# A change to a kernel

A Trainium2 kernel in raw Bass. Each change is traced through the code before it is run; then its result is given, and at the end why.

## The inputs

From the reference program:

~~~python
kernel_name = 'mk_recurrent_d2_jaxref_r8_09fd78'
~~~

The reference program's inputs, by name, type and shape:

~~~text
L0_attn_x: float32 [8, 256, 256]
L0_attn_Wq: float32 [256, 256]
L0_attn_Wk: float32 [256, 64]
L0_attn_Wv: float32 [256, 64]
L0_attn_Wo: float32 [256, 256]
L0_ffn_norm_w: float32 [256]
L0_ffn_gate_w: float32 [16, 256]
L0_ffn_gate_b: float32 [16]
L0_ffn_w1: float32 [16, 512, 256]
L0_ffn_b1: float32 [16, 512]
L0_ffn_w2: float32 [16, 256, 256]
L0_ffn_b2: float32 [16, 256]
L1_attn_wq: float32 [256, 256]
L1_attn_wk: float32 [256, 256]
L1_attn_wv: float32 [256, 256]
L1_attn_wo: float32 [256, 256]
L1_ffn_wq_gate: int32 [704, 256]
L1_ffn_s_gate: float32 [704]
L1_ffn_wq_up: int32 [704, 256]
L1_ffn_s_up: float32 [704]
L1_ffn_wq_down: int32 [256, 704]
L1_ffn_s_down: float32 [256]
~~~

## The kernel

This version passes the check below. Parts that the changes do not touch are left out, as marked.

~~~python
from contextlib import ExitStack
import numpy as np
import concourse.bass as bass
from concourse import mybir
ALU = mybir.AluOpType
ACT = mybir.ActivationFunctionType
AX = mybir.AxisListType
F32 = mybir.dt.float32
F32R = mybir.dt.float32r
BF16 = mybir.dt.bfloat16
I32 = mybir.dt.int32
U32 = mybir.dt.uint32
P = 128
B, T, D = 8, 256, 256
QT = T // P
KC = D // P
NT = B * QT
H0, G0, HD0 = 32, 8, 8
H1, HD1 = 16, 16
E, TOPK, I = 16, 4, 256
BLOCKS = NT * TOPK + E - 1
BPB = 12
HID = 704
HC = (HID + P - 1) // P
ROWS = [min(P, HID - c * P) for c in range(HC)]
EPS = 1e-5
BIG = float(2.0 ** 100)
ALPHA, LIMIT = 1.702, 7.0
NOT_A_LOGIT = -3.0e38
CHOSEN = 3.0e38
def build(nc, a, out):
    tokens = nc.dram_tensor("expert_tokens", [BLOCKS * P, 1], U32).ap()
    t_rows = nc.dram_tensor("normed_rows", [NT * P, D], F32).ap()
    y_rows = nc.dram_tensor("expert_rows", [BLOCKS * P, D], F32).ap()
    s_rows = nc.dram_tensor("attention_rows", [(NT + QT) * P, D], F32).ap()
    with ExitStack() as ctx:
        def sb(name, shape, dt=F32):
            return ctx.enter_context(nc.sbuf_tensor(name, shape, dt))
# ... lines 39 to 55 left out
        m["bank"] = [ctx.enter_context(nc.psum_tensor(f"bank{i}", [P, 512], F32)) for i in range(8)]
# ... lines 57 to 59 left out
def sems(nc, ctx, names):
    return {n: ctx.enter_context(nc.semaphore(n)) for n in names}
# ... lines 62 to 64 left out
    def then(self, ins):
        self.n += 1
        ins.then_inc(self.sem, 1)
        return ins
    def wait(self):
        self.eng.wait_ge(self.sem, self.base + self.n)
    def link(self, ins):
        self.then(ins)
        self.wait()
RSQRT_STEPS = 14
# ... lines 75 to 77 left out
    for _ in range(4):
# ... lines 79 to 81 left out
def route(nc, a, m, tokens, t_rows):
    x, mr, bank = m["x"], m["mean_rstd"], m["bank"]
    CH = 4
    with ExitStack() as ctx:
        def sb(name, shape, dt=F32):
            return ctx.enter_context(nc.sbuf_tensor(name, shape, dt))
# ... lines 88 to 120 left out
        before = sb("before", [P, P], BF16)
# ... lines 122 to 164 left out
        def _(pool):
            pool.memset(zeros[:], 0).then_inc(s["pool_set"], 1)
        @block.tensor
        def _(pe):
            pe.wait_ge(s["consts_in"], 16 * CONSTS)
            with pe.Fori(0, B) as b:
                pe.wait_ge(s["t_made"], 1 + QT * b + QT)
                for k in range(KC):
                    for i in range(QT):
                        ins = pe.transpose(bank[0][:, (k * QT + i) * P:(k * QT + i + 1) * P],
                                           t[:, i, k * P:(k + 1) * P], m["ident"][:])
                ins.then_inc(s["t_turned"], 1)
                pe.wait_ge(s["t_cols"], 1 + b + 1)
                pe.wait_ge(s["logits"], 1 + b)
                for i in range(QT):
                    for k in range(KC):
                        ins = pe.matmul(bank[1][:, i * E:(i + 1) * E], tT[:, k, i * P:(i + 1) * P],
                                        gate_w[:, k, :], start=(k == 0), stop=(k == KC - 1))
                ins.then_inc(s["logit_psum"], 1)
            pe.wait_ge(s["mask_bf"], 1)
            pe.matmul(bank[2][:, 0:NT * E], before[:], mk_bf[:].rearrange("p n e -> p (n e)"), start=True, stop=True)
            pe.matmul(bank[3][:, 0:NT * E], ones[:], mk_bf[:].rearrange("p n e -> p (n e)"),
                      start=True, stop=True).then_inc(s["counted"], 1)
        @block.scalar
        def _(act):
            with act.Fori(0, B) as b:
                act.wait_ge(s["t_turned"], 1 + b + 1)
                act.activation(tT[:].rearrange("p k t -> p (k t)"), bank[0][:], ACT.Copy).then_inc(s["t_cols"], 1)
            act.wait_ge(s["exp_in"], 1)
            act.activation(ex[:], ex[:], ACT.Exp).then_inc(s["exp_out"], 1)
# ... lines 195 to 283 left out
CONSTS = 13
def weave(attention, other, steps):
    tick, attending, beside = 0, True, True
    while attending or beside:
        if attending:
            attending = next(attention, "end") != "end"
        for _ in range(steps.get(tick, 0) if attending else 1):
            beside = beside and next(other, "end") != "end"
        tick += 1
def batches(eng, batch):
    batch(0, 0, 0, 0)
    with eng.Fori(1, B - 1) as b:
        batch(b, b * BPB - BPB, b * (BPB // 2) - BPB // 2, BPB)
    done = (B - 2) * BPB
    batch(B - 1, done, done // 2, BLOCKS - done)
def layer0(nc, a, m, tokens, t_rows, y_rows, s_rows):
    x, mr, bank = m["x"], m["mean_rstd"], m["bank"]
    S, C, MISC, HB, TB, YB = bank[0:2], bank[2:4], bank[4], bank[5], bank[6], bank[7]
    RING = bank[0:4]
    HJ = H0 // 4
    QKV = D + 2 * G0 * HD0
    ROT = D + G0 * HD0
    ROW_FILLS, KEY_FILLS = 3 * HJ, 3 * G0
    EXPERTS_AT = {1: 1, 2: 3, 3: 4, 33: 4, 66: 1, 67: 2, 68: 2, 69: 2,
                  **{t: 1 for t in range(10, 33, 2)}, **{t: 1 for t in range(35, 66, 2)}}
    with ExitStack() as ctx:
        def sb(name, shape, dt=F32):
            return ctx.enter_context(nc.sbuf_tensor(name, shape, dt))
        counts = ("xn_made xn_turned xn_cols qkv_psum rot v_made stacked q_turned q_cols k_turned k_cols "
                          "row_scores row_max max_turned max_rows shift_even shift_odd key_scores probs ctx_psum ctx_out "
                          "ctx_turned ctx_norm norm_steps s_psum s_made s_stored "
                          "picked rows_turned rows_cols hidden gate_in lin_in tanh_done lin_scaled mid acted "
                          "act_turned act_cols y_psum y_made y_stored").split()
# ... lines 317 to 326 left out
        xnT = sb("xnT", [P, KC, T])
        t1 = sb("rot_a", [P, ROT])
        t2 = sb("rot_b", [P, ROT])
        qT = sb("qT", [P, HJ, T], F32R)
        kT = sb("kT", [P, 2, 4, T], F32R)
# ... lines 332 to 369 left out
            def batch(b, first, pairs, blocks):
                def attention():
                    def send_shift(g):
                        sp.wait_ge(s["key_scores"], 1 + KEY_FILLS * b + 3 * max(g - 1, 0))
                        if g == 0:
                            sp.wait_ge(s["max_rows"], 1 + 2 * b + 2)
                        sp.dma_start(m["shift"][0:1, g % 2, :, :].bitcast(F32),
                                     nmaxT[4 * g:4 * g + 4, :].bitcast(F32)).then_inc(shift_in[g % 2], 16)
                    for _ in range(33):
                        yield
                    send_shift(0)
                    send_shift(1)
                    yield
                    for g in range(G0):
                        if 1 <= g < G0 - 1:
                            send_shift(g + 1)
                        for _ in range(4):
                            yield
                    for _ in range(4):
                        yield
                    sp.wait_ge(s["s_made"], 1 + b + 1)
                    sp.dma_start(s_rows.rearrange("(n p) d -> p n d", p=P)[:, bass.ds(b * QT, QT), :],
                                 s_sb[:]).then_inc(s["s_stored"], 16)
                    yield
                def experts():
                    yield
                    for k in range(blocks + 1 if blocks else 0):
                        if k < blocks:
                            yield
                        if k >= 1:
                            yield
                        if k < blocks:
                            yield
                        if k >= 1:
                            sp.wait_ge(s["y_made"], 1 + first + k)
                            sp.dma_start(y_rows[bass.ds((first + k - 1) * P, P), :], y[:]).then_inc(s["y_stored"], 16)
                            yield
                weave(attention(), experts(), EXPERTS_AT)
# ... lines 408 to 431 left out
            def batch(first, pairs, blocks, ahead):
                for k in range(blocks):
                    if k + 2 < blocks + ahead:
                        pool.wait_ge(s["rows_turned"], 1 + (first + k) + 1)
                        pool.wait_ge(gathered[k % 2], 16 * (pairs + k // 2 + 1))
                        gather(first + k + 2, k % 2)
# ... lines 438 to 693 left out
        def _(dve):
            V = nc.vector
# ... lines 696 to 711 left out
            STEPS = 5 * QT + 4
# ... lines 713 to 833 left out
                weave(attention(), experts(), EXPERTS_AT)
                assert c.n == STEPS, c.n
            batches(dve, batch)
def layer1(nc, a, m, y_rows, s_rows, out):
    x, mr, bank = m["x"], m["mean_rstd"], m["bank"]
    S, C, MISC, HB, TB, YB = bank[0:2], bank[2:4], bank[4], bank[5], bank[6], bank[7]
    PAIRS, GROUPS = H1 // 2, H1 // 4
    HEAD_AT = 20
    FFN_AT = {4: 1, 5: 1, 6: 1, 12: 1, 18: 1, 24: 1, 26: 1, 27: 1, 38: 1}
    ROW_FILLS, KEY_FILLS = GROUPS + PAIRS, 3 * GROUPS
    CHOICES = QT * TOPK
    with ExitStack() as ctx:
        def sb(name, shape, dt=F32):
            return ctx.enter_context(nc.sbuf_tensor(name, shape, dt))
        counts = ("s_in picked1 head_steps steps1 f_made f_tanh x_made xn_made1 xn_turned1 xn_cols1 qk_psum v_psum "
                          "v_cols stacked1 q_turned1 q_cols1 k_turned1 k_low k_high row_scores1 row_max1 max_turned1 "
                          "max_rows1 shift_even1 shift_odd1 key_scores1 probs1 ctx_psum1 ctx_out1 ctx_turned1 ctx_norm1 "
                          "cx_turned cx_cols s_psum1 s_made1 "
                          "hid_psum hid_tanh hid_mid hid_made down_psum down_made out_tanh out_mid out_made stored").split()
        s = sems(nc, ctx, ["attn_in", "ffn_in", "prep", "rows_in1"] + counts)
        shift_in = [s["shift_even1"], s["shift_odd1"]]
        w_qkv = sb("w_qkv1", [P, KC, 3 * D])
        w_o = sb("w_o1", [P, KC, D])
        raw = sb("raw", [P, KC, HID], I32)
        w_gate = sb("w_gate1", [P, KC, HID])
        w_up = sb("w_up1", [P, KC, HID])
        w_down = sb("w_down1", [P, HC, D])
        s_gate = sb("s_gate", [P, HC])
        s_up = sb("s_up", [P, HC])
        s_both = sb("s_both", [P, HC])
        s_down = sb("s_down", [P, D])
        s0 = sb("s0", [P, QT, D])
# ... lines 866 to 876 left out
        xnT = sb("xnT1", [P, KC, T])
        qs = sb("qs1", [P, QT, 4 * D])
        ks = sb("ks1", [P, QT, 4 * D])
        qT = sb("qT1", [P, PAIRS, T], F32R)
        kT = sb("kT1", [P, PAIRS, 2, T], F32R)
# ... lines 882 to 888 left out
        cx = sb("cx1", [P, QT, D])
        cxT = sb("cxT1", [P, KC, T])
        s1 = sb("s1", [P, QT, D])
        htanh = sb("htanh", [P, T])
        hmid = sb("hmid", [P, T])
        hid = sb("hid", [P, 2, T])
        down = sb("down", [P, QT, D])
# ... lines 896 to 899 left out
        def _(sp):
            for name in counts:
                sp.sem_inc(s[name], 1)
            sp.dma_start(w_qkv[:], a["wqkv1"].rearrange("(c p) n -> p c n", p=P)).then_inc(s["attn_in"], 16)
            sp.dma_start(w_o[:], a["wo1"].rearrange("(c p) n -> p c n", p=P)).then_inc(s["attn_in"], 16)
            full = HID // P
            for name, dst in (("s_gate", s_gate), ("s_up", s_up)):
                sp.dma_start(dst[:, 0:full], a[name]).then_inc(s["ffn_in"], 16)
                sp.dma_start(dst[0:ROWS[-1], full:], a[name + "_rest"]).then_inc(s["ffn_in"], 16)
            sp.dma_start(s_down[:], a["s_down"].partition_broadcast(P)).then_inc(s["ffn_in"], 16)
            sp.dma_start(raw[:], a["w_gate"].rearrange("(c p) n -> p c n", p=P)).then_inc(s["ffn_in"], 16)
            sp.wait_ge(s["prep"], 3)
            sp.dma_start(raw[:], a["w_up"].rearrange("(c p) n -> p c n", p=P)).then_inc(s["ffn_in"], 16)
            sp.wait_ge(s["prep"], 4)
            rd = raw[:].rearrange("p c n -> p (c n)")
            for c in range(HC - 1):
                sp.dma_start(rd[:, c * D:(c + 1) * D], a["w_down"][c * P:(c + 1) * P, :]).then_inc(s["ffn_in"], 16)
            sp.wait_ge(s["prep"], 5)
            sp.dma_start(rd[0:ROWS[-1], 0:D], a["w_down"][(HC - 1) * P:, :]).then_inc(s["ffn_in"], 16)
            sv = s_rows.rearrange("(n p) d -> p n d", p=P)
            ov = out.rearrange("b (i p) d -> p (b i) d", p=P)
            sp.dma_start(s0[:], sv[:, 0:QT, :]).then_inc(s["s_in"], 16)
            def next_rows(b):
                sp.wait_ge(s["x_made"], 1 + QT * b + QT)
                sp.dma_start(s0[:], sv[:, bass.ds(b * QT + QT, QT), :]).then_inc(s["s_in"], 16)
            def batch(b, last):
                def attention():
                    for t in range(27):
                        if t == HEAD_AT + 2 and not last:
                            next_rows(b + 1)
                        yield
                    for g in range(GROUPS):
                        sp.wait_ge(s["key_scores1"], 1 + KEY_FILLS * b + 3 * max(g - 1, 0))
                        if g == 0:
                            sp.wait_ge(s["max_rows1"], 1 + 2 * b + 2)
                        sp.dma_start(m["shift"][0:1, g % 2, :, :].bitcast(F32),
                                     nmaxT[4 * g:4 * g + 4, :].bitcast(F32)).then_inc(shift_in[g % 2], 16)
                        for _ in range(4):
                            yield
                    for _ in range(5):
                        yield
                    sp.wait_ge(s["out_made"], 1 + QT * b + QT)
                    sp.dma_start(ov[:, bass.ds(b * QT, QT), :], dout[:]).then_inc(s["stored"], 16)
                    yield
                for _ in attention():
                    pass
            next_rows(0)
            with sp.Fori(0, B - 1) as b:
                batch(b, False)
            batch(B - 1, True)
            sp.wait_ge(s["stored"], 1 + 16 * B)
            sp.wait_ge(s["s_in"], 1 + 16 * (B + 1))
        @block.gpsimd
        def _(pool):
            pool.memset(ready[:], 0.0).then_inc(s["picked1"], 1)
            pool.wait_ge(s["picked1"], 1 + 1)
            with pool.Fori(0, B) as b:
                pool.wait_ge(s["f_made"], 1 + QT * b)
                nc.gpsimd.tensor_copy(rows_no[:], m["slots"][:, bass.ds(b * QT, QT), :].rearrange("p i k -> p (i k)")
                                      ).then_inc(s["picked1"], 1)
                pool.wait_ge(s["picked1"], 1 + 2 * b + 2)
                nc.gpsimd.tensor_tensor(ready[:, 1:2], ready[:, 0:1], ready[:, 0:1], ALU.add).then_inc(s["picked1"], 1)
                for c in range(CHOICES):
                    nc.gpsimd.indirect_dma_start(rows[:, c, :], None, y_rows,
                                                 bass.IndirectOffsetOnAxis(rows_no[:, c:c + 1], 0)).then_inc(s["rows_in1"], 16)
                pool.wait_ge(s["rows_in1"], 16 * CHOICES * (b + 1))
        @block.tensor
        def _(pe):
            pe.wait_ge(s["attn_in"], 32)
            pe.wait_ge(s["prep"], 9)
            def batch(b, last):
                def attention():
                    yield
# ... lines 973 to 997 left out
                    for f_ in range(8):
                        src = qs if f_ < 4 else ks
                        if f_ == 0:
                            pe.wait_ge(s["stacked1"], 1 + 2 * QT * b + 2 * QT)
                        if 2 <= f_ < 6:
                            pe.wait_ge(s["q_cols1"], 1 + 4 * b + f_ - 1)
                        if f_ >= 6:
                            pe.wait_ge(s["k_low"], 1 + 4 * b + f_ - 5)
                            pe.wait_ge(s["k_high"], 1 + 4 * b + f_ - 5)
                        for c in range(2):
                            for i in range(QT):
                                j = 2 * (f_ % 4) + c
                                ins = pe.transpose(S[f_ % 2][:, (c * QT + i) * P:(c * QT + i + 1) * P],
                                                   src[:, i, j * P:(j + 1) * P], m["ident"][:])
                        ins.then_inc(s["q_turned1" if f_ < 4 else "k_turned1"], 1)
                        yield
                    pe.wait_ge(s["k_low"], 1 + 4 * b + 4)
                    pe.wait_ge(s["k_high"], 1 + 4 * b + 4)
                    for f_ in range(ROW_FILLS):
                        if f_ >= 2:
                            pe.wait_ge(s["row_max1"], 1 + ROW_FILLS * b + f_ - 1)
                        o = S[f_ % 2]
                        if f_ < GROUPS:
                            for c in range(2):
                                j = 2 * f_ + c
# ... lines 1023 to 1102 left out
                    yield
                    yield
                def feed_forward():
                    for c in range(HC + 1):
                        if c < HC:
                            r = ROWS[c]
                            if c == 0:
                                pe.wait_ge(s["xn_cols1"], 1 + b + 1)
                            pe.wait_ge(s["hid_made"], 1 + HC * b + c)
                            for n, w in enumerate((w_gate, w_up)):
                                for k in range(KC):
                                    ins = pe.matmul(HB[0:r, n * T:(n + 1) * T], w[:, k, c * P:c * P + r], xnT[:, k, :],
                                                    start=(k == 0), stop=(k == KC - 1))
                            ins.then_inc(s["hid_psum"], 1)
                        if c >= 1:
                            d_ = c - 1
                            r = ROWS[d_]
                            pe.wait_ge(s["hid_made"], 1 + HC * b + d_ + 1)
                            if d_ == 0:
                                pe.wait_ge(s["down_made"], 1 + QT * b)
                            for i, o in enumerate((TB, YB)):
                                ins = pe.matmul(o[:, 0:D], hid[0:r, d_ % 2, i * P:(i + 1) * P], w_down[0:r, d_, :],
                                                start=(d_ == 0), stop=(d_ == HC - 1))
                            ins.then_inc(s["down_psum"], 1)
                        yield
                weave(attention(), feed_forward(), FFN_AT)
# ... lines 1129 to 1131 left out
        @block.scalar
        def _(act):
            def head(b):
                for i in range(QT):
                    act.wait_ge(s["f_made"], 1 + QT * b + i + 1)
                    act.activation(ft[:, i, :], f[:, i, :], ACT.Tanh, scale=0.5).then_inc(s["f_tanh"], 1)
            def batch(b, last):
                def attention():
                    yield
                    yield
                    act.wait_ge(s["xn_turned1"], 1 + b + 1)
                    act.activation(xnT[:].rearrange("p k t -> p (k t)"), MISC[:], ACT.Copy).then_inc(s["xn_cols1"], 1)
                    yield
                    act.wait_ge(s["v_psum"], 1 + b + 1)
# ... lines 1146 to 1149 left out
                    yield
                    for f_ in range(4):
                        act.wait_ge(s["q_turned1"], 1 + 4 * b + f_ + 1)
                        act.activation(qT[:, 2 * f_:2 * f_ + 2, :].rearrange("p c t -> p (c t)"), S[f_ % 2][:],
                                       ACT.Copy).then_inc(s["q_cols1"], 1)
                        yield
                    for f_ in range(4):
                        act.wait_ge(s["k_turned1"], 1 + 4 * b + f_ + 1)
                        act.activation(kT[0:64, 2 * f_:2 * f_ + 2, 0, :], S[f_ % 2][0:64, :].rearrange("p (c t) -> p c t", c=2),
                                       ACT.Copy).then_inc(s["k_low"], 1)
                        yield
                    for t in range(14, 14 + ROW_FILLS + 1):
                        if t == HEAD_AT and not last:
                            head(b + 1)
                        yield
                    def evacuate(g):
                        act.wait_ge(s["ctx_psum1"], 1 + GROUPS * b + g + 1)
                        act.wait_ge(s["ctx_turned1"], 1 + GROUPS * b + max(g - 1, 0))
                        act.activation(ctx_sb[:, g % 2, :], C[g % 2][:, 0:T], ACT.Copy).then_inc(s["ctx_out1"], 1)
                    for g in range(GROUPS):
# ... lines 1170 to 1191 left out
                    for i in range(QT):
                        act.wait_ge(s["down_made"], 1 + QT * b + i + 1)
                        act.activation(dtanh[:, i, :], down[:, i, :], ACT.Tanh, scale=0.5).then_inc(s["out_tanh"], 1)
                    yield
                def feed_forward():
                    for c in range(HC):
                        r = ROWS[c]
                        if c == 0:
                            act.wait_ge(s["prep"], 9)
                        act.wait_ge(s["hid_psum"], 1 + HC * b + c + 1)
                        act.wait_ge(s["hid_mid"], 1 + HC * b + c)
                        act.activation(htanh[0:r, :], HB[0:r, 0:T], ACT.Tanh,
                                       scale=s_gate[0:r, c:c + 1]).then_inc(s["hid_tanh"], 1)
                        yield
                    yield
                weave(attention(), feed_forward(), FFN_AT)
            head(0)
            with act.Fori(0, B - 1) as b:
                batch(b, False)
            batch(B - 1, True)
        @block.vector
        def _(dve):
            V = nc.vector
            full = HID // P
            V.memset(kT[:].rearrange("p h g t -> p (h g t)").bitcast(F32), 0.0).then_inc(s["prep"], 1)
            V.memset(v[:], 0.0).then_inc(s["prep"], 1)
            dve.wait_ge(s["ffn_in"], 16 * 6)
            V.tensor_scalar(w_gate[:], raw[:], -128.0, None, ALU.add).then_inc(s["prep"], 1)
            dve.wait_ge(s["ffn_in"], 16 * 7)
            V.tensor_scalar(w_up[:], raw[:], -128.0, None, ALU.add).then_inc(s["prep"], 1)
            rd = raw[:].rearrange("p c n -> p (c n)")
            dve.wait_ge(s["ffn_in"], 16 * (7 + full))
            V.tensor_scalar(w_down[:, 0:full, :].rearrange("p c n -> p (c n)"), rd[:, 0:full * D], -128.0, None,
                            ALU.add).then_inc(s["prep"], 1)
            dve.wait_ge(s["ffn_in"], 16 * (8 + full))
            V.tensor_scalar(w_down[0:ROWS[-1], full, :], rd[0:ROWS[-1], 0:D], -128.0, None, ALU.add).then_inc(s["prep"], 1)
            dve.wait_ge(s["prep"], 2)
            V.memset(v[:, :, :, HD1:HD1 + 1], 1.0).then_inc(s["prep"], 1)
            V.scalar_tensor_tensor(out=s_both[:, 0:full], in0=s_gate[:, 0:full], scalar=0.5, in1=s_up[:, 0:full],
                                   op0=ALU.mult, op1=ALU.mult).then_inc(s["steps1"], 1)
            V.scalar_tensor_tensor(out=s_both[0:ROWS[-1], full:], in0=s_gate[0:ROWS[-1], full:], scalar=0.5,
                                   in1=s_up[0:ROWS[-1], full:], op0=ALU.mult, op1=ALU.mult).then_inc(s["steps1"], 1)
            dve.wait_ge(s["steps1"], 1 + 2)
            V.tensor_scalar(s_gate[:, 0:full], s_gate[:, 0:full], 0.5, None, ALU.mult).then_inc(s["prep"], 1)
            V.tensor_scalar(s_gate[0:ROWS[-1], full:], s_gate[0:ROWS[-1], full:], 0.5, None, ALU.mult).then_inc(s["prep"], 1)
            BASE = 2
            HEAD = QT * (TOPK + 2 + 2) + 3 + RSQRT_STEPS
            STEPS = 2 * QT + GROUPS
            def head(b):
# ... lines 1241 to 1278 left out
                    c.then(V.bn_aggr(mv[:, :, i], stats[:, i, :]))
                c.wait()
                c.link(V.tensor_scalar(ve[:], mv[:, 1, :], EPS, None, ALU.add))
                rsqrt(nc, c, ve[:], mv[:, 1, :], w2[:])
                dve.wait_ge(s["xn_turned1"], 1 + b)
                for i in range(QT):
                    V.tensor_scalar(xn[:, i, :], xs[i], mv[:, 0, i:i + 1], mv[:, 1, i:i + 1],
                                    ALU.subtract, ALU.mult).then_inc(s["xn_made1"], 1)
                assert c.n == HEAD, c.n
            def batch(b, last):
                c = Chain(dve, s["steps1"], 1 + b * STEPS + BASE)
                xs = [x[:, bass.ds(b * QT + i, 1), :].rearrange("p o d -> p (o d)") for i in range(QT)]
                def normalise(g):
                    dve.wait_ge(s["ctx_turned1"], 1 + GROUPS * b + g + 1)
                    o = MISC[:, 0:T].rearrange("p (i j r) -> p i j r", i=QT, j=4)
                    c.link(V.reciprocal(rec[:], o[:, :, :, HD1]))
                    V.tensor_tensor(cx[:, :, 64 * g:64 * g + 64].rearrange("p i (j d) -> p i j d", j=4), o[:, :, :, 0:HD1],
                                    rec[:].unsqueeze(3).broadcast_to([P, QT, 4, HD1]), ALU.mult).then_inc(s["ctx_norm1"], 1)
                def attention():
                    coming = iter(()) if last else head(b + 1)
                    for _ in range(4):
                        yield
                    for i in range(QT):
# ... lines 1302 to 1315 left out
                    for f_ in range(4):
                        dve.wait_ge(s["k_turned1"], 1 + 4 * b + f_ + 1)
                        V.tensor_copy(kT[64:P, 2 * f_:2 * f_ + 2, 1, :],
                                      S[f_ % 2][64:P, :].rearrange("p (c t) -> p c t", c=2)).then_inc(s["k_high"], 1)
                        yield
                    for f_ in range(ROW_FILLS):
                        dve.wait_ge(s["row_scores1"], 1 + ROW_FILLS * b + f_ + 1)
                        o = S[f_ % 2]
                        if f_ < GROUPS:
                            dst, src = nmax[:, 0, 4 * f_:4 * f_ + 4], o[:].rearrange("p (g t) -> p g t", g=4)
                        else:
                            j = f_ - GROUPS
                            dst, src = nmax[:, 1, 2 * j:2 * j + 2], o[:].rearrange("p (g t) -> p g t", g=2)
                        V.tensor_reduce(dst, src, AX.X, ALU.max, negate=True).then_inc(s["row_max1"], 1)
                        if 14 + f_ in (HEAD_AT, HEAD_AT + 1, HEAD_AT + 2):
                            next(coming, None)
                        yield
                    dve.wait_ge(s["max_turned1"], 1 + b + 1)
                    for u in range(2):
                        dve.wait_ge(shift_in[u], 1 + 16 * (GROUPS // 2) * b)
                    V.tensor_copy(nmaxT[:, 0:T], MISC[0:H1, 0:T]).then_inc(s["max_rows1"], 1)
                    V.tensor_copy(nmaxT[:, T:], MISC[0:H1, P:T]).then_inc(s["max_rows1"], 1)
                    yield
# ... lines 1339 to 1347 left out
                    yield
                    yield
                    yield
                    for i, o in enumerate((TB, YB)):
                        if i == 0:
                            dve.wait_ge(s["down_psum"], 1 + HC * b + HC)
                        V.tensor_tensor(down[:, i, :], o[:, 0:D], s_down[:], ALU.mult).then_inc(s["down_made"], 1)
                    yield
                    for i in range(QT):
                        dve.wait_ge(s["out_tanh"], 1 + QT * b + i + 1)
# ... lines 1358 to 1365 left out
                    dve.wait_ge(s["stored"], 1 + 16 * b)
                    for i in range(QT):
                        V.tensor_tensor(dout[:, i, :], xs[i], dtanh[:, i, :], ALU.add).then_inc(s["out_made"], 1)
                def feed_forward():
                    for c_ in range(HC):
                        r = ROWS[c_]
                        dve.wait_ge(s["hid_tanh"], 1 + HC * b + c_ + 1)
                        V.scalar_tensor_tensor(out=hmid[0:r, :], in0=htanh[0:r, :], scalar=1.0, in1=HB[0:r, 0:T],
                                               op0=ALU.add, op1=ALU.mult).then_inc(s["hid_mid"], 1)
                        dve.wait_ge(s["hid_mid"], 1 + HC * b + c_ + 1)
                        if c_ >= 2:
                            dve.wait_ge(s["down_psum"], 1 + HC * b + c_ - 1)
                        else:
                            dve.wait_ge(s["down_psum"], 1 + HC * b)
                        V.scalar_tensor_tensor(out=hid[0:r, c_ % 2, :], in0=HB[0:r, T:2 * T], scalar=s_both[0:r, c_:c_ + 1],
                                               in1=hmid[0:r, :], op0=ALU.mult, op1=ALU.mult).then_inc(s["hid_made"], 1)
                        yield
                    yield
                weave(attention(), feed_forward(), FFN_AT)
                assert c.n == STEPS, (c.n, STEPS)
            for _ in head(0):
                pass
            with dve.Fori(0, B - 1) as b:
                batch(b, False)
            batch(B - 1, True)
def constants():
# ... lines 1392 to 1420 left out
    full = HID // P * P
# ... lines 1422 to 1438 left out
def kernel(**inputs):
# ... lines 1440 to 1443 left out
    for name, v in {**layout(inputs), **constants()}.items():
        v = np.ascontiguousarray(v)
        arrays[f"in_{name}"] = v
        a[name] = nc.dram_tensor(f"in_{name}", v.shape, mybir.dt.from_np(v.dtype), kind="ExternalInput").ap()
    out = nc.dram_tensor("out_x", [B, T, D], F32, kind="ExternalOutput").ap()
# ... lines 1449 to 1452 left out
~~~

## The check

Each version is built for the chip and then run in the instruction-level simulator with its race detector on. The run must end, and the outputs must be finite and agree with the reference within bounds. A version can fail by a data race, a semaphore race, a deadlock, NaN or inf, wrong values, a read of memory that it has not written, or a refusal by the build. The simulator fills memory that was never written with NaN and refuses most reads of bytes that still belong to an earlier tile.

## Change 1, to the kernel above

~~~diff
--- before.py
+++ after.py
@@ -834,12 +834,19 @@
                 weave(attention(), experts(), EXPERTS_AT)
                 assert c.n == STEPS, c.n
             batches(dve, batch)
+def beside(attention, head, at):
+    for tick, _ in enumerate(attention):
+        if tick in at:
+            next(head, None)
+        yield
+    assert next(head, None) is None
 def layer1(nc, a, m, y_rows, s_rows, out):
     x, mr, bank = m["x"], m["mean_rstd"], m["bank"]
-    S, C, MISC, HB, TB, YB = bank[0:2], bank[2:4], bank[4], bank[5], bank[6], bank[7]
+    S, C, MISC, HIDDEN, DOWN = bank[0:2], bank[2:4], bank[4], bank[5:7], bank[7]
+    RING = bank[0:4]
     PAIRS, GROUPS = H1 // 2, H1 // 4
-    HEAD_AT = 20
-    FFN_AT = {4: 1, 5: 1, 6: 1, 12: 1, 18: 1, 24: 1, 26: 1, 27: 1, 38: 1}
+    HEAD_AT = {28: 0, 32: 1, 35: 2, 38: 3}
+    FFN_AT = {3: 1, 4: 1, 9: 1, 20: 1, 26: 2, 43: 1, 44: 1}
     ROW_FILLS, KEY_FILLS = GROUPS + PAIRS, 3 * GROUPS
     CHOICES = QT * TOPK
     with ExitStack() as ctx:
@@ -850,7 +857,7 @@
                           "max_rows1 shift_even1 shift_odd1 key_scores1 probs1 ctx_psum1 ctx_out1 ctx_turned1 ctx_norm1 "
                           "cx_turned cx_cols s_psum1 s_made1 "
                           "hid_psum hid_tanh hid_mid hid_made down_psum down_made out_tanh out_mid out_made stored").split()
-        s = sems(nc, ctx, ["attn_in", "ffn_in", "prep", "rows_in1"] + counts)
+        s = sems(nc, ctx, ["attn_in", "ffn_in", "cleared", "cast", "scales", "scales_in", "rows_in1"] + counts)
         shift_in = [s["shift_even1"], s["shift_odd1"]]
         w_qkv = sb("w_qkv1", [P, KC, 3 * D])
         w_o = sb("w_o1", [P, KC, D])
@@ -889,7 +896,7 @@
         cx = sb("cx1", [P, QT, D])
         cxT = sb("cxT1", [P, KC, T])
         s1 = sb("s1", [P, QT, D])
-        htanh = sb("htanh", [P, T])
+        htanh = sb("htanh", [P, 2, T])
         hmid = sb("hmid", [P, T])
         hid = sb("hid", [P, 2, T])
         down = sb("down", [P, QT, D])
@@ -900,44 +907,51 @@
         def _(sp):
             for name in counts:
                 sp.sem_inc(s[name], 1)
+            sv = s_rows.rearrange("(n p) d -> p n d", p=P)
+            ov = out.rearrange("b (i p) d -> p (b i) d", p=P)
+            sp.dma_start(s0[:], sv[:, 0:QT, :]).then_inc(s["s_in"], 16)
             sp.dma_start(w_qkv[:], a["wqkv1"].rearrange("(c p) n -> p c n", p=P)).then_inc(s["attn_in"], 16)
             sp.dma_start(w_o[:], a["wo1"].rearrange("(c p) n -> p c n", p=P)).then_inc(s["attn_in"], 16)
             full = HID // P
             for name, dst in (("s_gate", s_gate), ("s_up", s_up)):
-                sp.dma_start(dst[:, 0:full], a[name]).then_inc(s["ffn_in"], 16)
-                sp.dma_start(dst[0:ROWS[-1], full:], a[name + "_rest"]).then_inc(s["ffn_in"], 16)
-            sp.dma_start(s_down[:], a["s_down"].partition_broadcast(P)).then_inc(s["ffn_in"], 16)
+                sp.dma_start(dst[:, 0:full], a[name]).then_inc(s["scales_in"], 16)
+                sp.dma_start(dst[0:ROWS[-1], full:], a[name + "_rest"]).then_inc(s["scales_in"], 16)
+            sp.dma_start(s_down[:], a["s_down"].partition_broadcast(P)).then_inc(s["scales_in"], 16)
             sp.dma_start(raw[:], a["w_gate"].rearrange("(c p) n -> p c n", p=P)).then_inc(s["ffn_in"], 16)
-            sp.wait_ge(s["prep"], 3)
+            sp.wait_ge(s["cast"], 1)
             sp.dma_start(raw[:], a["w_up"].rearrange("(c p) n -> p c n", p=P)).then_inc(s["ffn_in"], 16)
-            sp.wait_ge(s["prep"], 4)
+            sp.wait_ge(s["cast"], 2)
             rd = raw[:].rearrange("p c n -> p (c n)")
             for c in range(HC - 1):
                 sp.dma_start(rd[:, c * D:(c + 1) * D], a["w_down"][c * P:(c + 1) * P, :]).then_inc(s["ffn_in"], 16)
-            sp.wait_ge(s["prep"], 5)
+            sp.wait_ge(s["cast"], 3)
             sp.dma_start(rd[0:ROWS[-1], 0:D], a["w_down"][(HC - 1) * P:, :]).then_inc(s["ffn_in"], 16)
-            sv = s_rows.rearrange("(n p) d -> p n d", p=P)
-            ov = out.rearrange("b (i p) d -> p (b i) d", p=P)
-            sp.dma_start(s0[:], sv[:, 0:QT, :]).then_inc(s["s_in"], 16)
             def next_rows(b):
                 sp.wait_ge(s["x_made"], 1 + QT * b + QT)
                 sp.dma_start(s0[:], sv[:, bass.ds(b * QT + QT, QT), :]).then_inc(s["s_in"], 16)
             def batch(b, last):
                 def attention():
-                    for t in range(27):
-                        if t == HEAD_AT + 2 and not last:
-                            next_rows(b + 1)
-                        yield
-                    for g in range(GROUPS):
+                    def send_shift(g):
                         sp.wait_ge(s["key_scores1"], 1 + KEY_FILLS * b + 3 * max(g - 1, 0))
                         if g == 0:
                             sp.wait_ge(s["max_rows1"], 1 + 2 * b + 2)
                         sp.dma_start(m["shift"][0:1, g % 2, :, :].bitcast(F32),
                                      nmaxT[4 * g:4 * g + 4, :].bitcast(F32)).then_inc(shift_in[g % 2], 16)
+                    for _ in range(26):
+                        yield
+                    send_shift(0)
+                    send_shift(1)
+                    yield
+                    for g in range(GROUPS):
+                        if 1 <= g < GROUPS - 1:
+                            send_shift(g + 1)
                         for _ in range(4):
                             yield
-                    for _ in range(5):
-                        yield
+                    for _ in range(4):
+                        yield
+                    if not last:
+                        next_rows(b + 1)
+                    yield
                     sp.wait_ge(s["out_made"], 1 + QT * b + QT)
                     sp.dma_start(ov[:, bass.ds(b * QT, QT), :], dout[:]).then_inc(s["stored"], 16)
                     yield
@@ -953,8 +967,7 @@
         def _(pool):
             pool.memset(ready[:], 0.0).then_inc(s["picked1"], 1)
             pool.wait_ge(s["picked1"], 1 + 1)
-            with pool.Fori(0, B) as b:
-                pool.wait_ge(s["f_made"], 1 + QT * b)
+            def gather_rows(b):
                 nc.gpsimd.tensor_copy(rows_no[:], m["slots"][:, bass.ds(b * QT, QT), :].rearrange("p i k -> p (i k)")
                                       ).then_inc(s["picked1"], 1)
                 pool.wait_ge(s["picked1"], 1 + 2 * b + 2)
@@ -963,10 +976,26 @@
                     nc.gpsimd.indirect_dma_start(rows[:, c, :], None, y_rows,
                                                  bass.IndirectOffsetOnAxis(rows_no[:, c:c + 1], 0)).then_inc(s["rows_in1"], 16)
                 pool.wait_ge(s["rows_in1"], 16 * CHOICES * (b + 1))
+            gather_rows(0)
+            full = HID // P
+            pool.wait_ge(s["ffn_in"], 16)
+            nc.gpsimd.tensor_scalar(w_gate[:], raw[:], -128.0, None, ALU.add).then_inc(s["cast"], 1)
+            pool.wait_ge(s["ffn_in"], 16 * 2)
+            nc.gpsimd.tensor_scalar(w_up[:], raw[:], -128.0, None, ALU.add).then_inc(s["cast"], 1)
+            rd = raw[:].rearrange("p c n -> p (c n)")
+            pool.wait_ge(s["ffn_in"], 16 * (2 + full))
+            nc.gpsimd.tensor_scalar(w_down[:, 0:full, :].rearrange("p c n -> p (c n)"), rd[:, 0:full * D], -128.0, None,
+                                    ALU.add).then_inc(s["cast"], 1)
+            pool.wait_ge(s["ffn_in"], 16 * (3 + full))
+            nc.gpsimd.tensor_scalar(w_down[0:ROWS[-1], full, :], rd[0:ROWS[-1], 0:D], -128.0, None,
+                                    ALU.add).then_inc(s["cast"], 1)
+            with pool.Fori(1, B) as b:
+                pool.wait_ge(s["f_made"], 1 + QT * b)
+                gather_rows(b)
         @block.tensor
         def _(pe):
             pe.wait_ge(s["attn_in"], 32)
-            pe.wait_ge(s["prep"], 9)
+            pe.wait_ge(s["cleared"], 3)
             def batch(b, last):
                 def attention():
                     yield
@@ -999,24 +1028,21 @@
                         src = qs if f_ < 4 else ks
                         if f_ == 0:
                             pe.wait_ge(s["stacked1"], 1 + 2 * QT * b + 2 * QT)
-                        if 2 <= f_ < 6:
-                            pe.wait_ge(s["q_cols1"], 1 + 4 * b + f_ - 1)
-                        if f_ >= 6:
-                            pe.wait_ge(s["k_low"], 1 + 4 * b + f_ - 5)
-                            pe.wait_ge(s["k_high"], 1 + 4 * b + f_ - 5)
+                        if f_ >= 4:
+                            pe.wait_ge(s["q_cols1"], 1 + 4 * b + f_ - 3)
                         for c in range(2):
                             for i in range(QT):
                                 j = 2 * (f_ % 4) + c
-                                ins = pe.transpose(S[f_ % 2][:, (c * QT + i) * P:(c * QT + i + 1) * P],
+                                ins = pe.transpose(RING[f_ % 4][:, (c * QT + i) * P:(c * QT + i + 1) * P],
                                                    src[:, i, j * P:(j + 1) * P], m["ident"][:])
                         ins.then_inc(s["q_turned1" if f_ < 4 else "k_turned1"], 1)
                         yield
                     pe.wait_ge(s["k_low"], 1 + 4 * b + 4)
                     pe.wait_ge(s["k_high"], 1 + 4 * b + 4)
                     for f_ in range(ROW_FILLS):
-                        if f_ >= 2:
-                            pe.wait_ge(s["row_max1"], 1 + ROW_FILLS * b + f_ - 1)
-                        o = S[f_ % 2]
+                        if f_ >= 4:
+                            pe.wait_ge(s["row_max1"], 1 + ROW_FILLS * b + f_ - 3)
+                        o = RING[f_ % 4]
                         if f_ < GROUPS:
                             for c in range(2):
                                 j = 2 * f_ + c
@@ -1103,26 +1129,28 @@
                     yield
                     yield
                 def feed_forward():
-                    for c in range(HC + 1):
+                    for c in range(HC + 2):
                         if c < HC:
                             r = ROWS[c]
                             if c == 0:
                                 pe.wait_ge(s["xn_cols1"], 1 + b + 1)
-                            pe.wait_ge(s["hid_made"], 1 + HC * b + c)
+                                pe.wait_ge(s["cast"], 4)
+                            pe.wait_ge(s["hid_made"], 1 + HC * b + max(c - 1, 0))
                             for n, w in enumerate((w_gate, w_up)):
                                 for k in range(KC):
-                                    ins = pe.matmul(HB[0:r, n * T:(n + 1) * T], w[:, k, c * P:c * P + r], xnT[:, k, :],
-                                                    start=(k == 0), stop=(k == KC - 1))
+                                    ins = pe.matmul(HIDDEN[c % 2][0:r, n * T:(n + 1) * T], w[:, k, c * P:c * P + r],
+                                                    xnT[:, k, :], start=(k == 0), stop=(k == KC - 1))
                             ins.then_inc(s["hid_psum"], 1)
-                        if c >= 1:
-                            d_ = c - 1
+                        if c >= 2:
+                            d_ = c - 2
                             r = ROWS[d_]
                             pe.wait_ge(s["hid_made"], 1 + HC * b + d_ + 1)
                             if d_ == 0:
                                 pe.wait_ge(s["down_made"], 1 + QT * b)
-                            for i, o in enumerate((TB, YB)):
-                                ins = pe.matmul(o[:, 0:D], hid[0:r, d_ % 2, i * P:(i + 1) * P], w_down[0:r, d_, :],
-                                                start=(d_ == 0), stop=(d_ == HC - 1))
+                            for i in range(QT):
+                                ins = pe.matmul(DOWN[:, i * D:(i + 1) * D], hid[0:r, d_ % 2, i * P:(i + 1) * P],
+                                                w_down[0:r, d_, :], start=(d_ == 0 and i == 0),
+                                                stop=(d_ == HC - 1 and i == QT - 1), skip_group_check=True)
                             ins.then_inc(s["down_psum"], 1)
                         yield
                 weave(attention(), feed_forward(), FFN_AT)
@@ -1132,9 +1160,11 @@
         @block.scalar
         def _(act):
             def head(b):
+                yield
                 for i in range(QT):
                     act.wait_ge(s["f_made"], 1 + QT * b + i + 1)
                     act.activation(ft[:, i, :], f[:, i, :], ACT.Tanh, scale=0.5).then_inc(s["f_tanh"], 1)
+                yield
             def batch(b, last):
                 def attention():
                     yield
@@ -1150,17 +1180,15 @@
                     yield
                     for f_ in range(4):
                         act.wait_ge(s["q_turned1"], 1 + 4 * b + f_ + 1)
-                        act.activation(qT[:, 2 * f_:2 * f_ + 2, :].rearrange("p c t -> p (c t)"), S[f_ % 2][:],
+                        act.activation(qT[:, 2 * f_:2 * f_ + 2, :].rearrange("p c t -> p (c t)"), RING[f_ % 4][:],
                                        ACT.Copy).then_inc(s["q_cols1"], 1)
                         yield
                     for f_ in range(4):
                         act.wait_ge(s["k_turned1"], 1 + 4 * b + f_ + 1)
-                        act.activation(kT[0:64, 2 * f_:2 * f_ + 2, 0, :], S[f_ % 2][0:64, :].rearrange("p (c t) -> p c t", c=2),
+                        act.activation(kT[0:64, 2 * f_:2 * f_ + 2, 0, :], RING[f_ % 4][0:64, :].rearrange("p (c t) -> p c t", c=2),
                                        ACT.Copy).then_inc(s["k_low"], 1)
                         yield
-                    for t in range(14, 14 + ROW_FILLS + 1):
-                        if t == HEAD_AT and not last:
-                            head(b + 1)
+                    for _ in range(ROW_FILLS + 1):
                         yield
                     def evacuate(g):
                         act.wait_ge(s["ctx_psum1"], 1 + GROUPS * b + g + 1)
@@ -1197,44 +1225,27 @@
                     for c in range(HC):
                         r = ROWS[c]
                         if c == 0:
-                            act.wait_ge(s["prep"], 9)
+                            act.wait_ge(s["scales"], 4)
                         act.wait_ge(s["hid_psum"], 1 + HC * b + c + 1)
-                        act.wait_ge(s["hid_mid"], 1 + HC * b + c)
-                        act.activation(htanh[0:r, :], HB[0:r, 0:T], ACT.Tanh,
+                        act.wait_ge(s["hid_mid"], 1 + HC * b + max(c - 1, 0))
+                        act.activation(htanh[0:r, c % 2, :], HIDDEN[c % 2][0:r, 0:T], ACT.Tanh,
                                        scale=s_gate[0:r, c:c + 1]).then_inc(s["hid_tanh"], 1)
                         yield
                     yield
-                weave(attention(), feed_forward(), FFN_AT)
-            head(0)
+                    yield
+                weave(attention() if last else beside(attention(), head(b + 1), HEAD_AT), feed_forward(), FFN_AT)
+            for _ in head(0):
+                pass
             with act.Fori(0, B - 1) as b:
                 batch(b, False)
             batch(B - 1, True)
         @block.vector
         def _(dve):
             V = nc.vector
-            full = HID // P
-            V.memset(kT[:].rearrange("p h g t -> p (h g t)").bitcast(F32), 0.0).then_inc(s["prep"], 1)
-            V.memset(v[:], 0.0).then_inc(s["prep"], 1)
-            dve.wait_ge(s["ffn_in"], 16 * 6)
-            V.tensor_scalar(w_gate[:], raw[:], -128.0, None, ALU.add).then_inc(s["prep"], 1)
-            dve.wait_ge(s["ffn_in"], 16 * 7)
-            V.tensor_scalar(w_up[:], raw[:], -128.0, None, ALU.add).then_inc(s["prep"], 1)
-            rd = raw[:].rearrange("p c n -> p (c n)")
-            dve.wait_ge(s["ffn_in"], 16 * (7 + full))
-            V.tensor_scalar(w_down[:, 0:full, :].rearrange("p c n -> p (c n)"), rd[:, 0:full * D], -128.0, None,
-                            ALU.add).then_inc(s["prep"], 1)
-            dve.wait_ge(s["ffn_in"], 16 * (8 + full))
-            V.tensor_scalar(w_down[0:ROWS[-1], full, :], rd[0:ROWS[-1], 0:D], -128.0, None, ALU.add).then_inc(s["prep"], 1)
-            dve.wait_ge(s["prep"], 2)
-            V.memset(v[:, :, :, HD1:HD1 + 1], 1.0).then_inc(s["prep"], 1)
-            V.scalar_tensor_tensor(out=s_both[:, 0:full], in0=s_gate[:, 0:full], scalar=0.5, in1=s_up[:, 0:full],
-                                   op0=ALU.mult, op1=ALU.mult).then_inc(s["steps1"], 1)
-            V.scalar_tensor_tensor(out=s_both[0:ROWS[-1], full:], in0=s_gate[0:ROWS[-1], full:], scalar=0.5,
-                                   in1=s_up[0:ROWS[-1], full:], op0=ALU.mult, op1=ALU.mult).then_inc(s["steps1"], 1)
-            dve.wait_ge(s["steps1"], 1 + 2)
-            V.tensor_scalar(s_gate[:, 0:full], s_gate[:, 0:full], 0.5, None, ALU.mult).then_inc(s["prep"], 1)
-            V.tensor_scalar(s_gate[0:ROWS[-1], full:], s_gate[0:ROWS[-1], full:], 0.5, None, ALU.mult).then_inc(s["prep"], 1)
-            BASE = 2
+            V.memset(kT[:].rearrange("p h g t -> p (h g t)").bitcast(F32), 0.0).then_inc(s["cleared"], 1)
+            V.memset(v[:], 0.0).then_inc(s["cleared"], 1)
+            dve.wait_ge(s["cleared"], 2)
+            V.memset(v[:, :, :, HD1:HD1 + 1], 1.0).then_inc(s["cleared"], 1)
             HEAD = QT * (TOPK + 2 + 2) + 3 + RSQRT_STEPS
             STEPS = 2 * QT + GROUPS
             def head(b):
@@ -1279,6 +1290,7 @@
                     c.then(V.bn_aggr(mv[:, :, i], stats[:, i, :]))
                 c.wait()
                 c.link(V.tensor_scalar(ve[:], mv[:, 1, :], EPS, None, ALU.add))
+                yield
                 rsqrt(nc, c, ve[:], mv[:, 1, :], w2[:])
                 dve.wait_ge(s["xn_turned1"], 1 + b)
                 for i in range(QT):
@@ -1286,7 +1298,7 @@
                                     ALU.subtract, ALU.mult).then_inc(s["xn_made1"], 1)
                 assert c.n == HEAD, c.n
             def batch(b, last):
-                c = Chain(dve, s["steps1"], 1 + b * STEPS + BASE)
+                c = Chain(dve, s["steps1"], 1 + b * STEPS)
                 xs = [x[:, bass.ds(b * QT + i, 1), :].rearrange("p o d -> p (o d)") for i in range(QT)]
                 def normalise(g):
                     dve.wait_ge(s["ctx_turned1"], 1 + GROUPS * b + g + 1)
@@ -1295,7 +1307,6 @@
                     V.tensor_tensor(cx[:, :, 64 * g:64 * g + 64].rearrange("p i (j d) -> p i j d", j=4), o[:, :, :, 0:HD1],
                                     rec[:].unsqueeze(3).broadcast_to([P, QT, 4, HD1]), ALU.mult).then_inc(s["ctx_norm1"], 1)
                 def attention():
-                    coming = iter(()) if last else head(b + 1)
                     for _ in range(4):
                         yield
                     for i in range(QT):
@@ -1316,19 +1327,17 @@
                     for f_ in range(4):
                         dve.wait_ge(s["k_turned1"], 1 + 4 * b + f_ + 1)
                         V.tensor_copy(kT[64:P, 2 * f_:2 * f_ + 2, 1, :],
-                                      S[f_ % 2][64:P, :].rearrange("p (c t) -> p c t", c=2)).then_inc(s["k_high"], 1)
+                                      RING[f_ % 4][64:P, :].rearrange("p (c t) -> p c t", c=2)).then_inc(s["k_high"], 1)
                         yield
                     for f_ in range(ROW_FILLS):
                         dve.wait_ge(s["row_scores1"], 1 + ROW_FILLS * b + f_ + 1)
-                        o = S[f_ % 2]
+                        o = RING[f_ % 4]
                         if f_ < GROUPS:
                             dst, src = nmax[:, 0, 4 * f_:4 * f_ + 4], o[:].rearrange("p (g t) -> p g t", g=4)
                         else:
                             j = f_ - GROUPS
                             dst, src = nmax[:, 1, 2 * j:2 * j + 2], o[:].rearrange("p (g t) -> p g t", g=2)
                         V.tensor_reduce(dst, src, AX.X, ALU.max, negate=True).then_inc(s["row_max1"], 1)
-                        if 14 + f_ in (HEAD_AT, HEAD_AT + 1, HEAD_AT + 2):
-                            next(coming, None)
                         yield
                     dve.wait_ge(s["max_turned1"], 1 + b + 1)
                     for u in range(2):
@@ -1348,10 +1357,10 @@
                     yield
                     yield
                     yield
-                    for i, o in enumerate((TB, YB)):
+                    for i in range(QT):
                         if i == 0:
                             dve.wait_ge(s["down_psum"], 1 + HC * b + HC)
-                        V.tensor_tensor(down[:, i, :], o[:, 0:D], s_down[:], ALU.mult).then_inc(s["down_made"], 1)
+                        V.tensor_tensor(down[:, i, :], DOWN[:, i * D:(i + 1) * D], s_down[:], ALU.mult).then_inc(s["down_made"], 1)
                     yield
                     for i in range(QT):
                         dve.wait_ge(s["out_tanh"], 1 + QT * b + i + 1)
@@ -1366,11 +1375,15 @@
                     dve.wait_ge(s["stored"], 1 + 16 * b)
                     for i in range(QT):
                         V.tensor_tensor(dout[:, i, :], xs[i], dtanh[:, i, :], ALU.add).then_inc(s["out_made"], 1)
+                    yield
                 def feed_forward():
+                    yield
                     for c_ in range(HC):
                         r = ROWS[c_]
+                        HB = HIDDEN[c_ % 2]
                         dve.wait_ge(s["hid_tanh"], 1 + HC * b + c_ + 1)
-                        V.scalar_tensor_tensor(out=hmid[0:r, :], in0=htanh[0:r, :], scalar=1.0, in1=HB[0:r, 0:T],
+                        dve.wait_ge(s["hid_made"], 1 + HC * b + c_)
+                        V.scalar_tensor_tensor(out=hmid[0:r, :], in0=htanh[0:r, c_ % 2, :], scalar=1.0, in1=HB[0:r, 0:T],
                                                op0=ALU.add, op1=ALU.mult).then_inc(s["hid_mid"], 1)
                         dve.wait_ge(s["hid_mid"], 1 + HC * b + c_ + 1)
                         if c_ >= 2:
@@ -1381,10 +1394,19 @@
                                                in1=hmid[0:r, :], op0=ALU.mult, op1=ALU.mult).then_inc(s["hid_made"], 1)
                         yield
                     yield
-                weave(attention(), feed_forward(), FFN_AT)
+                weave(attention() if last else beside(attention(), head(b + 1), HEAD_AT), feed_forward(), FFN_AT)
                 assert c.n == STEPS, (c.n, STEPS)
             for _ in head(0):
                 pass
+            full = HID // P
+            dve.wait_ge(s["scales_in"], 16 * 5)
+            V.scalar_tensor_tensor(out=s_both[:, 0:full], in0=s_gate[:, 0:full], scalar=0.5, in1=s_up[:, 0:full],
+                                   op0=ALU.mult, op1=ALU.mult).then_inc(s["scales"], 1)
+            V.scalar_tensor_tensor(out=s_both[0:ROWS[-1], full:], in0=s_gate[0:ROWS[-1], full:], scalar=0.5,
+                                   in1=s_up[0:ROWS[-1], full:], op0=ALU.mult, op1=ALU.mult).then_inc(s["scales"], 1)
+            dve.wait_ge(s["scales"], 2)
+            V.tensor_scalar(s_gate[:, 0:full], s_gate[:, 0:full], 0.5, None, ALU.mult).then_inc(s["scales"], 1)
+            V.tensor_scalar(s_gate[0:ROWS[-1], full:], s_gate[0:ROWS[-1], full:], 0.5, None, ALU.mult).then_inc(s["scales"], 1)
             with dve.Fori(0, B - 1) as b:
                 batch(b, False)
             batch(B - 1, True)
~~~

### Trace

1. Hunks in order.
- A helper `beside` steps `head` at ticks 28, 32, 35 and 38.
- Banks: HIDDEN = banks 5 and 6, DOWN = bank 7, RING = banks 0 to 3. `FFN_AT` is new.
- `prep` splits into `cleared`, `cast` and `scales`; `scales_in` takes the scale loads over from `ffn_in`. `htanh` gains a second slot.
- sp: the s0 load comes first, scales use `scales_in`, the shifts go through `send_shift`, and `next_rows` moves late.
- pool: `gather_rows(0)`, four casts, then `Fori(1, B)`.
- PE: q/k transposes and row fills use RING, the feed-forward is one step deeper, and DOWN holds both halves.
- act and dve: matching banks, four-part head, `BASE` gone, scale setup after `head(0)`.

2. Weight casts. `full` = 5, HC = 6, ROWS[-1] = 64. `ffn_in` counts w_gate 16, w_up 32, five w_down pieces 112, the rest 128. Pool waits 16, 32, 16*(2+5) = 112, 16*(3+5) = 128. Each refill of `raw` is preceded by `cast` at 1, 2 or 3, so the reader has finished. Each wait equals the full sum of the DMAs issued so far, so another DMA's partial increments cannot stand in. The operands are SBUF, not PSUM, so Pool may touch them. PE waits `cast` 4 at c == 0, before its first read of w_gate, w_up and w_down.

3. Scales. Five DMAs give 80, and dve waits 16*5, which also covers `s_down`. The two products raise `scales` to 2, dve waits 2, then s_gate is halved in place, reaching 4. Act waits 4 before using s_gate as a scale. dve reads `s_both` after its own wait on 2. Those two products formerly used `steps1`; the batch chain now starts at 1 + 8b, and sp's initial increment supplies the 1. Closed.

4. `cleared`: two memsets, a wait on 2, the ones column as the third. PE waits 3 before producing anything that act or dve copies into kT or v, so those writes follow transitively.

5. Pool start. `picked1`: sp's 1 plus the memset gives 2; batch 0 copy gives 3, wait 3, add gives 4; batch 1 copy gives 5, wait 1+2+2 = 5. Last b = 7: wait 17, with 1+1+14+1 = 17. `f_made` at b = 0 only asked for the initial 1, so dropping it loses nothing. Could sp and pool block each other at the start? `gather_rows(0)` needs nothing from sp beyond initialization, and the casts need only loads sp issues before the matching wait. sp reaches `next_rows(0)` after cast 3; `head(0)` needs the s0 load, which is now first. No cycle.

6. Transposes in RING. PE f_ = 0..3 fill banks 0..3, and 4..7 reuse them with `q_cols1` at 1+4b+f_-3: f_ = 4 needs copy 1, f_ = 7 needs copy 4. Act and dve k loops read RING[f_ % 4] for 0..3, the same banks. Act reads partitions 0:64 and dve 64:128, different quadrants. Row fills 0..3 follow `k_low` and `k_high` of 4; fill 4 needs `row_max1` 1, fill 11 needs 8. Bank f_ % 4 matches each reader.
Do banks 2 and 3 have an older reader at f_ = 2? The visible one is act's copy of C into `ctx_sb`, with `ctx_turned1` and `cx` downstream of it. The PE lines that turn contexts and those that project v are left out. Whether v lands in C, and what guards it, cannot be read; this stays an uncertainty.

7. Feed-forward schedule. Steps sit at ticks 3, 4, 9, 20, 26, 26, 43, 44: eight. PE has HC+2 = 8, act 6+2, dve 1+6+1. At step k, PE fills c = k and does down k-2, act does tanh k, dve does c_ = k-1. PE c = 2 at tick 9 needs `hid_made` 1, made by dve at tick 4. At tick 26 PE c = 4 needs 3 (dve tick 20), and c = 5 needs 4. That is dve's first step of tick 26, which needs tanh 4 from act's tick 20 and `down_psum` 2 from PE's tick 20. dve c_ = 4 then needs tanh 5 and down 3, both following PE step 4. The tail: PE step 6 needs `hid_made` 5, dve c_ = 5 needs `down_psum` 4 from PE step 5, PE step 7 needs 6. All point backward.

8. Slots. PE overwrites HIDDEN[c % 2] after `hid_made` c-1, hence after dve finished c-2, whose own wait covered act's tanh. c = 1 asks for 6b: the previous batch's c = 5 in the same bank is included. Act writes `htanh[c % 2]` after `hid_mid` c-1, the mid of c-2. `hmid` is single, and the new `hid_made` c_ wait orders its last reader. `hid[c_ % 2]` waits for down c_-2 through `down_psum` c_-1. PE, act and dve on banks 5 and 6 never meet in one bank unordered.

9. DOWN. Do two groups in one bank lose sums? The Trainium skill's PSUM page says a start clears the bits of the whole bank in the written quadrants, without clearing data. `start=(d_ == 0 and i == 0)` is issued once; i = 1 at d_ = 0 finds bits clear and overwrites; later passes add. Columns 0:256 and 256:512 are disjoint and fill exactly 2 KiB. dve reads after all six `down_psum`, and the next batch waits `down_made` 1+2b. Correct.

10. `beside` and head. Act: two yields, tanh runs on the second call, at tick 32. dve previously took three calls, so one more yield makes four, matching ticks 28, 32, 35, 38; the final assert sees None. f at 28 precedes tanh at 32. `normalise` uses `rec` and its own chain, while head's `ve` and `mv` are separate names. The xn write waits on `xn_turned1` of the earlier batch.

11. Sync engine. `send_shift(0)` and `(1)` both wait 12b, g = 2 waits 3 more, g = 3 waits 6 more: each slot's last reader has finished. All four go out once per batch, so dve's 1+32b holds. `next_rows(b+1)` waits `x_made` from head(b+1), done by about tick 38, before the `out_made` wait that dve meets later. The data for head(b+1) came from the preceding call. The last call reads row block B, inside NT+QT.

12. Weighing. `htanh` adds 1 KiB per partition; the total cannot be formed. No printed line fails. The riskiest new access is the f_ = 2 transpose into bank 2, formerly guarded by `q_cols1`; for reuse within a batch the line `pe.wait_ge(s["q_cols1"], 1 + 4 * b + f_ - 3)` closes it, while the v projection's bank is unseen. The forecast is a pass, with a PSUM race there as the main alternative.

Verdict before the run: it passes the check (chance of passing: 77 in 100).

### Result

The version passed the check.

## Why change 1 passed

A near version failed with a data race:

~~~text
RaceCondition: Single-core race (core 0)
WRITE(hmid) without proper synchronization with prior op READ(hmid) which is DVE instruction #1167, but this WRITE is only synchronized with DVE instructions through #1166.
[cut]
~~~

From that version to this one:

~~~diff
--- before.py
+++ after.py
@@ -1383,4 +1383,5 @@
                         HB = HIDDEN[c_ % 2]
                         dve.wait_ge(s["hid_tanh"], 1 + HC * b + c_ + 1)
+                        dve.wait_ge(s["hid_made"], 1 + HC * b + c_)
                         V.scalar_tensor_tensor(out=hmid[0:r, :], in0=htanh[0:r, c_ % 2, :], scalar=1.0, in1=HB[0:r, 0:T],
                                                op0=ALU.add, op1=ALU.mult).then_inc(s["hid_mid"], 1)
~~~

The easiest place to break is `hmid`, which stays one tile while HIDDEN and `htanh` get two slots. In the kernel before the change, PE filled step c only after `hid_made` reached 1 + HC * b + c. The chain `hid_psum`, `hid_tanh` therefore told dve that the previous reader of `hmid` had finished.

PE now waits only for 1 + HC * b + max(c - 1, 0), so `hid_tanh` for c_ proves completion only through c_ - 2. Example at b = 0, c_ = 1: PE's wait is 1, met by the initial increment, so nothing in that chain orders the c_ = 0 read of `hmid`. For c_ = 1 the added `dve.wait_ge(s["hid_made"], 1 + HC * b + c_)` asks for 2, which is reached when that reader completes.

The near version lacks only this line. Its message names the WRITE(hmid) against READ(hmid) of DVE instruction #1167, with synchronization only through #1166. The write is likely the next step's first `scalar_tensor_tensor`.

The deciding rule, with the message: dve's program order does not count as ordering, and a wait that covers the reader's completion, or an explicit drain, is needed. Whether a chip would overwrite those bytes early is not run.

The trace in hindsight. The forecast was right. Step 8 decided it: "`hmid` is single, and the new `hid_made` c_ wait orders its last reader", which is the line the near version lacks. Step 8 does not say why the old chain through PE stopped covering that read. Step 12 ranked the f_ = 2 transpose into bank 2 as riskiest; step 6 left its older reader open because those lines are left out. The pass settles that doubt for the simulator, and the open space total of step 12 for the build.

To carry over. When a producer is allowed to run one step further ahead through doubled buffers, check every intermediate left single, here `hmid`, for a same-engine read whose completion was known only through the old, tighter wait.
